# A change to a kernel

A Trainium2 kernel in Tile for eight cores. Each change is traced through the code before it is run; then its result is given, and at the end why.

## The inputs

From the reference program:

~~~python
kernel_name = 'mk_vit_tower_d1_tok_img768_r4_87a2d4'
~~~

The reference program's inputs, by name, type and shape, before any split over the cores:

~~~text
x: bfloat16 [16, 3, 96, 96]
L0_tok_proj_w: bfloat16 [192, 768]
L0_tok_proj_b: bfloat16 [192]
L0_tok_cls_token: bfloat16 [1, 1, 192]
L0_tok_pos_embedding: bfloat16 [1, 37, 192]
L0_attn_W_qkv: bfloat16 [192, 576]
L0_attn_W_proj: bfloat16 [192, 192]
L0_attn_b_proj: bfloat16 [192]
L0_attn_gamma: bfloat16 [192]
L0_attn_beta: bfloat16 [192]
L0_attn_random_features: bfloat16 [64, 16]
L0_ffn_router_w: bfloat16 [8, 192]
L0_ffn_w1: bfloat16 [8, 192, 768]
L0_ffn_w2: bfloat16 [8, 768, 192]
~~~

## The kernel

This version passes the check below.

~~~python
import numpy as np
import ml_dtypes
import concourse.bass as bass
import concourse.tile as tile
from concourse import mybir
from concourse.replica_groups import PhysicalAddress, get_dma_mask_from_physical, logical_to_physical_core_id
BF = mybir.dt.bfloat16
F32 = mybir.dt.float32
U32 = mybir.dt.uint32
AX = mybir.AxisListType
OP = mybir.AluOpType
AF = mybir.ActivationFunctionType
ET = mybir.EngineType
T = 74
NI = 37
D = 192
H = 12
E = 8
FF = 768
def input_shard_spec():
    return {"x": (("core_a", "core_b", "hbm"), None, None, None)}
def _bf16(v):
    return float(np.float32(v).astype(ml_dtypes.bfloat16))
def _selector():
    sel = np.zeros((39, T), np.float32)
    for t in range(T):
        sel[t % NI, t] = 1.0
        sel[38 if t % NI == 0 else 37, t] = 1.0
    return sel.astype(ml_dtypes.bfloat16)
def _constants():
    mask = np.zeros((128, 256), np.float32)
    for p in range(128):
        h = (p % 64) // 16
        mask[p, h * 64:(h + 1) * 64] = 1.0 if p < 64 else -0.5
    ind = np.zeros((128, 2), np.float32)
    ind[:NI, 0] = 1.0
    ind[NI:T, 1] = 1.0
    return np.concatenate([ind, mask], axis=1).astype(ml_dtypes.bfloat16)
C_IND, C_MASK, C_END = 0, 2, 258
EPS_HI = _bf16(64e-6 / 128)
EPS_LO = _bf16(64e-6 / 128 - EPS_HI)
def kernel(tc, ins, outs):
    with tc.manual_schedule(engines={ET.PE, ET.Activation, ET.DVE, ET.Pool, ET.SP}):
        _body(tc, ins, outs)
def _body(tc, ins, outs):
    nc = tc.nc
    x = ins["x"]
    proj_w, proj_b = ins["L0_tok_proj_w"], ins["L0_tok_proj_b"]
    cls, pos = ins["L0_tok_cls_token"], ins["L0_tok_pos_embedding"]
    wqkv, wproj, bproj = ins["L0_attn_W_qkv"], ins["L0_attn_W_proj"], ins["L0_attn_b_proj"]
    gamma, beta, rf = ins["L0_attn_gamma"], ins["L0_attn_beta"], ins["L0_attn_random_features"]
    rw, w1, w2 = ins["L0_ffn_router_w"], ins["L0_ffn_w1"], ins["L0_ffn_w2"]
    out = outs[0]
    V, S, G, P = nc.vector, nc.scalar, nc.gpsimd, nc.tensor
    table = nc.inline_tensor(_constants(), name="consts")
    selt = nc.inline_tensor(_selector(), name="selt")
    with tc.sbuf_pool(name="sb", bufs=1) as sb, tc.psum_pool(name="ps", bufs=1) as psp:
        def st(shape, dt, name):
            return sb.tile(shape, dt, name=name)
        def ps(bank, shape, dt, name):
            return psp.tile(shape, dt, name=name, tag=f"b{bank}")
        S.preload_act_table(AF.Abs_reciprocal_sqrt)
        x2 = st([72, 8, 6, 16], BF, "x2")
        nc.sync.dma_start(out=x2[:].rearrange("q y w z -> q (y w z)"),
                          in_=x[:].rearrange("b c (hp r py) x -> (b c hp r) (py x)", r=2, py=8))
        pw = st([96, 2, 768], BF, "pw")
        pwv = proj_w[:].rearrange("(c p) k -> p c k", p=96)
        for g in range(2):
            nc.sync.dma_start(out=pw[:, :, 384 * g:384 * g + 384], in_=pwv[:, :, 384 * g:384 * g + 384])
        wq = st([96, 2, 576], BF, "wq")
        nc.sync.dma_start(out=wq[:], in_=wqkv[:].rearrange("(c p) k -> p c k", p=96))
        con = st([128, C_END], BF, "con")
        nc.sync.dma_start(out=con[:], in_=table[:])
        rfs = st([64, 16], BF, "rfs")
        nc.sync.dma_start(out=rfs[:], in_=rf[:])
        w1s = st([128, E // 2, 3 * FF], BF, "w1s")
        w2s = st([128, 3 * E, 2 * D], BF, "w2s")
        w1v = w1[:].rearrange("(g h) (p c) f -> (h p) g (c f)", h=2, c=3)
        w2v = w2[:].rearrange("e (j p r) d -> p (e j) (r d)", p=128, r=2)
        wp = st([96, 2, D], BF, "wp")
        nc.sync.dma_start(out=wp[:], in_=wproj[:].rearrange("(c p) k -> p c k", p=96))
        rws = st([8, D], BF, "rws")
        nc.sync.dma_start(out=rws[:], in_=rw[:])
        bet = st([T, D], BF, "bet")
        gam = st([T, D], BF, "gam")
        for a, b in ((0, 1), (1, 4)):
            nc.sync.dma_start(out=w1s[:, a:b, :], in_=w1v[:, a:b, :])
            if a == 0:
                nc.sync.dma_start(out=bet[:], in_=beta[:].unsqueeze(0).to_broadcast([T, D]))
                nc.sync.dma_start(out=gam[:], in_=gamma[:].unsqueeze(0).to_broadcast([T, D]))
        for a, b in ((0, 4), (4, 8)):
            nc.sync.dma_start(out=w2s[:, 3 * a:3 * b, :], in_=w2v[:, 3 * a:3 * b, :])
        wz = st([128, 256], BF, "wz")
        V.memset(wz[:], 0.0)
        perm = st([72, 72], BF, "perm")
        pv = perm[:].rearrange("q (a r h) -> q a r h", r=2, h=6)
        V.memset(perm[:], 0.0)
        G.affine_select(out=pv, in_=pv, compare_op=OP.not_equal, fill=1.0, base=0,
                        pattern=[[-12, 6], [-1, 2], [-2, 6]], channel_multiplier=1)
        ident = st([128, 128], BF, "ident")
        V.memset(ident[:], 0.0)
        G.affine_select(out=ident[:], in_=ident[:], compare_op=OP.not_equal, fill=1.0, base=0,
                        pattern=[[-1, 128]], channel_multiplier=1)
        bias = st([39, D], BF, "bias")
        sel = st([39, T], BF, "sel")
        G.dma_start(out=bias[0:37, :], in_=pos[0])
        G.dma_start(out=sel[:], in_=selt[:])
        G.dma_start(out=bias[37:38, :], in_=proj_b[:].unsqueeze(0))
        G.dma_start(out=bias[38:39, :], in_=cls[0])
        bpr = st([97, D], BF, "bpr")
        G.dma_start(out=bpr[96:97, :], in_=bproj[:].unsqueeze(0))
        hc = st([97, D], BF, "hc")
        V.memset(hc[64:97, :], 0.0)
        xT = st([128, 6, T], BF, "xT")
        V.memset(xT[:].rearrange("p k (b n) -> p k b n", b=2)[:, :, :, 0:1], 0.0)
        dg = st([97, T], BF, "dg")
        V.memset(dg[64:97, :], 1.0)
        eps = st([T, 1], F32, "eps")
        V.memset(eps[:], 1e-5)
        ceps = st([T, 1], F32, "ceps")
        V.memset(ceps[:], D * D * 1e-5)
        iot = st([T, E], F32, "iot")
        for e in range(E):
            V.memset(iot[:, e:e + 1], float(e))
        kvs = st([128, 6, 2, 34], BF, "kvs")
        V.memset(kvs[:], 0.0)
        qps = st([128, 6, 2, 128], BF, "qps")
        V.memset(qps[:], 0.0)
        dum = ps(7, [128, 256], F32, "dum")
        def warm(n, cols=256):
            for _ in range(n):
                P.matmul(dum[:, 0:cols], wz[:, 0:128], wz[:, 0:cols], start=True, stop=True)
        warm(10)
        x2r = st([72, 6, 128], BF, "x2r")
        def reorder(op, lo, hi):
            op(x2r[:, lo:hi, :].rearrange("q w (y z) -> q w y z", y=8),
               x2[:, :, lo:hi, :].rearrange("q y w z -> q w y z"))
        reorder(S.copy, 4, 6)
        reorder(V.tensor_copy, 0, 4)
        er = st([128, 2, 128], BF, "er")
        V.memset(er[:, 0, :], EPS_HI)
        V.memset(er[:, 1, :], EPS_LO)
        pat = st([128, H, 17], BF, "pat")
        V.memset(pat[:], 0.0)
        V.memset(pat[:, :, 16:17], 1.0)
        gate = st([T, E], BF, "gate")
        acs0 = st([128, 128], BF, "acs0")
        acs1 = st([128, 128], BF, "acs1")
        V.memset(acs0[:], 0.0)
        V.memset(acs1[:], 0.0)
        hp_ = ps(0, [T, D], F32, "h")
        xtp = [ps(1 + b, [128, 6, 36], F32, f"xtp{b}") for b in range(2)]
        for w in range(6):
            for b in range(2):
                P.matmul(xtp[b][:, w, :], x2r[:, w, :], perm[:, 36 * b:36 * b + 36], start=True, stop=True)
        for b in range(2):
            dst = xT[:, :, b * NI + 1:(b + 1) * NI].rearrange("p k (h w) -> p k h w", w=6)
            src = xtp[b][:].rearrange("p w (k h) -> p k h w", h=6)
            (V.tensor_copy if b == 0 else S.copy)(dst, src)
        pwT = st([128, 6, D], BF, "pwT")
        for bank, lo, hi, op in ((3, 0, 2, V.tensor_copy), (4, 2, 3, S.copy), (5, 3, 5, V.tensor_copy), (6, 5, 6, S.copy)):
            wtp = ps(bank, [128, hi - lo, D], BF, f"wtp{lo}")
            for k in range(lo, hi):
                for c in range(2):
                    P.transpose(wtp[:, k - lo, 96 * c:96 * c + 96], pw[:, c, 128 * k:128 * k + 128], ident[0:96, 0:96])
            op(pwT[:, lo:hi, :], wtp[:])
        for k in (2, 0, 1, 3, 4, 5):
            P.matmul(hp_[:], xT[:, k, :], pwT[:, k, :], start=(k == 2), stop=False)
        P.matmul(hp_[:], sel[:], bias[:], start=False, stop=True)
        rfbig = st([128, 256], BF, "rfbig")
        rf4 = st([64, 4, 16], BF, "rf4")
        indf = st([T, 2], F32, "indf")
        vb = st([T, H, 2, 17], BF, "vb")
        wd = st([96, 2, 6, 2, 64], BF, "wd")
        for half in (1, 0):
            for r in range(2):
                G.tensor_copy(wd[:, :, 3 * half:3 * half + 3, r, :],
                              wq[:, :, 192 * half:192 * half + 192].rearrange("p c (g m) -> p c g m", g=3))
            if half == 1:
                G.tensor_copy(rf4[:], rfs[:].unsqueeze(1).to_broadcast([64, 4, 16]))
                G.tensor_copy(rfbig[64:128, :], con[64:128, C_MASK:C_MASK + 256])
        G.tensor_copy(indf[:], con[0:T, C_IND:C_IND + 2])
        G.tensor_copy(vb[:, :, :, 16], con[0:T, C_IND:C_IND + 2].unsqueeze(1).to_broadcast([T, H, 2]))
        wpm = st([96, 2], F32, "wpm")
        wpc = st([96, 2, D], BF, "wpc")
        bpm = st([97, 1], F32, "bpm")
        junk = st([97, D], BF, "junk")
        for c in range(2):
            S.activation(junk[0:96, :], wp[:, c, :], AF.Copy, scale=1.0 / D, accum_out=wpm[:, c:c + 1])
            if c == 0:
                S.activation(junk[96:97, :], bpr[96:97, :], AF.Copy, scale=1.0 / D, accum_out=bpm[96:97, :])
        for c in range(2):
            G.tensor_scalar(wpc[:, c, :], wp[:, c, :], wpm[:, c:c + 1], None, OP.subtract)
        identw = st([128, 256], BF, "identw")
        G.memset(identw[:], 0.0)
        G.affine_select(out=identw[:], in_=identw[:], compare_op=OP.not_equal, fill=1.0, base=0,
                        pattern=[[-1, 256]], channel_multiplier=1)
        id2 = st([128, 64], BF, "id2")
        G.tensor_tensor(id2[:], ident[:, 0:64], ident[:, 64:128], OP.add)
        every = st([37, 7, 2 * D], BF, "every")
        G.memset(every[:].rearrange("p r f -> p (r f)").bitcast(U32), 0)
        def scaled_transpose(bank, src, diag, name, fill=None):
            tp = ps(bank, [96, 2, T], F32, name + "_p")
            for c in range(2):
                P.matmul(tp[:, c, :], src[:, 96 * c:96 * c + 96], diag, start=True, stop=True)
            if fill is not None:
                fill()
            t = st([96, 2, T], BF, name)
            V.tensor_copy(t[:], tp[:])
            return t
        s6 = st([T, 6], F32, "s6")
        V.bn_stats(s6[:], hp_[:])
        mv = st([T, 2], F32, "mv")
        V.bn_aggr(mv[:], s6[:])
        rstd = st([T, 1], F32, "rstd")
        S.activation(rstd[:], mv[:, 1:2], AF.Abs_reciprocal_sqrt, bias=eps[:])
        S.preload_act_table(AF.Exp)
        warm(5)
        rfp = ps(5, [64, 64], F32, "rfp")
        P.matmul(rfp[:], rf4[:].rearrange("p a b -> p (a b)"), ident[0:64, 0:64], start=True, stop=True)
        rwp = ps(1, [128, 3, E], BF, "rwp")
        for c in range(3):
            for r in range(2):
                P.transpose(rwp[64 * r:64 * r + 64, c, :], rws[:, c::3], ident[0:8, 0:8])
        warm(3)
        V.tensor_scalar(hc[0:T, :], hp_[:], mv[:, 0:1], None, OP.subtract)
        V.tensor_scalar(dg[0:T, :], ident[0:T, 0:T], rstd[:], None, OP.mult)
        rwT = st([128, 3, E], BF, "rwT")
        S.activation(rwT[:], rwp[:], AF.Copy, scale=0.5)
        xnT = scaled_transpose(6, hc[0:T, :], dg[0:T, :], "xnT")
        V.tensor_tensor(rfbig[0:64, :].rearrange("p (a m) -> p a m", a=4),
                        con[0:64, C_MASK:C_MASK + 256].rearrange("p (a m) -> p a m", a=4),
                        rfp[:].unsqueeze(1).to_broadcast([64, 4, 64]), OP.mult)
        warm(3)
        qk = st([128, 6, T], BF, "qk")
        for half in (1, 0):
            qkp = ps(1 + half, [128, 3, T], F32, f"qkp{half}")
            for g in range(3):
                for c in range(2):
                    P.matmul(qkp[:, g, :], wd[:, c, 3 * half + g, :, :].rearrange("p a b -> p (a b)"), xnT[:, c, :], start=(c == 0), stop=(c == 1))
            for lo, hi in ((0, 2), (2, 3)) if half == 1 else ((0, 3),):
                sl = slice(3 * half + lo, 3 * half + hi)
                i0 = V.tensor_copy(qk[0:64, sl, :], qkp[0:64, lo:hi])
                i1 = S.activation(qk[64:128, sl, :], qkp[64:128, lo:hi], AF.Square)
                tc.declare_no_dep(i1.ins, i0.ins, reason="different PSUM quadrants")
                if lo == 2:
                    tc.declare_no_dep(i0.ins, prev.ins, reason="different PSUM quadrants")
                prev = i1
            if half == 1:
                vp = ps(6, [T, D], F32, "vp")
                for c in range(2):
                    P.matmul(vp[:], xnT[:, c, :], wq[:, c, 384:576], start=(c == 0), stop=(c == 1))
        warm(1)
        kps = st([T, FF], BF, "kps")
        kpp = [ps(3 + i, [T, 384], F32, f"kpp{i}") for i in range(2)]
        for i, col, g, f0, f1 in ((0, 0, 0, 0, 256), (0, 256, 1, 0, 128), (1, 0, 1, 128, 256), (1, 128, 2, 0, 256)):
            P.matmul(kpp[i][:, col:col + f1 - f0], qk[:, 3 + g, :], rfbig[:, f0:f1], start=True, stop=True)
        for i in range(2):
            S.activation(kps[:, 384 * i:384 * i + 384], kpp[i][:], AF.Exp)
        for b in range(2):
            V.tensor_scalar(vb[:, :, b, 0:16], vp[:].rearrange("p (h d) -> p h d", h=H), indf[:, b:b + 1], None, OP.mult)
        qpp = ps(5, [128, 6, T], F32, "qpp")
        for j in range(6):
            P.matmul(qpp[:, j, :], rfbig[:, 128 * (j % 2):128 * (j % 2) + 128], qk[:, j // 2, :], start=True, stop=True)
        for b in range(2):
            S.activation(qps[:, :, b, b * NI:(b + 1) * NI], qpp[:, :, b * NI:(b + 1) * NI], AF.Exp)
        hb = st([T, D], F32, "hb")
        V.tensor_tensor(hb[:], hp_[:], bet[:], OP.add)
        nd = ps(3, [128, H, 17], F32, "nd")
        ndf = nd[:].rearrange("p a b -> p (a b)")
        warm(2)
        for g in range(2):
            kvp = ps(1 + g, [128, 3, 2, 34], F32, f"kvp{g}")
            for j in range(3):
                P.matmul(kvp[:, j].rearrange("p a b -> p (a b)"), kps[:, 128 * (3 * g + j):128 * (3 * g + j) + 128],
                         vb[:, 2 * (3 * g + j):2 * (3 * g + j) + 2].rearrange("p h b d -> p (h b d)"), start=True, stop=True)
            if g == 1:
                for r in range(2):
                    P.matmul(ndf, er[:, r, :], pat[:].rearrange("p a b -> p (a b)"), start=(r == 0), stop=False)
            iv = []
            for r in range(2):
                op = S.copy if (g, r) == (1, 1) else V.tensor_copy
                iv.append(op(kvs[64 * r:64 * r + 64, 3 * g:3 * g + 3, :, 17 * r:17 * r + 17],
                             kvp[64 * r:64 * r + 64, :, r].rearrange("p j (b d) -> p j b d", b=2)))
            if g == 1:
                tc.declare_no_dep(iv[1].ins, iv[0].ins, reason="different PSUM quadrants")
        S.preload_act_table(AF.Abs_reciprocal_sqrt)
        V.tensor_scalar(hc[96:97, :], bpr[96:97, :], bpm[96:97, :], None, OP.subtract)
        yp = [ps(6 - i, [T, D], F32, f"yp{i}") for i in range(2)]
        warm(1)
        for j in range(6):
            for b in range(2):
                P.matmul(nd[:, 2 * j:2 * j + 2, :].rearrange("p a b -> p (a b)"), qps[:, j, b, :], kvs[:, j, b, :], start=False, stop=(j == 5 and b == 1))
        for i in range(2):
            P.matmul(yp[i][:], dg[:], hc[:], start=True, stop=False)
        warm(4)
        den = st([T, H], F32, "den")
        V.reciprocal(den[:], nd[0:T, :, 16])
        xat = st([T, H, 16], BF, "xat")
        V.tensor_tensor(xat[:], nd[0:T, :, 0:16], den[:].unsqueeze(2).to_broadcast([T, H, 16]), OP.mult)
        xap = ps(4, [96, 2, T], BF, "xap")
        for c in range(2):
            P.transpose(xap[:, c, :], xat[:, 6 * c:6 * c + 6, :].rearrange("p h d -> p (h d)"), ident[0:T, 0:T])
        warm(2)
        xa = st([96, 2, T], BF, "xa")
        V.tensor_copy(xa[:], xap[:])
        for i in range(2):
            for c in range(2):
                P.matmul(yp[i][:], xa[:, c, :], wpc[:, c, :], start=False, stop=(c == 1))
        warm(14)
        sq = st([T, D], BF, "sq")
        q2 = st([T, 1], F32, "q2")
        S.activation(sq[:], yp[0][:], AF.Square, accum_out=q2[:])
        r2 = st([T, 1], F32, "r2")
        S.activation(r2[:], q2[:], AF.Abs_reciprocal_sqrt, bias=eps[:], scale=1.0 / D)
        ya = st([T, D], F32, "ya")
        V.tensor_tensor(ya[:], yp[1][:], gam[:], OP.mult)
        h2 = st([T, D], F32, "h2")
        m3 = st([T, 1], F32, "m3")
        V.scalar_tensor_tensor(h2[:], ya[:], r2[:], hb[:], OP.mult, OP.add, accum_out=m3[:])
        sq3 = st([T, D], BF, "sq3")
        q3 = st([T, 1], F32, "q3")
        S.activation(sq3[:], h2[:], AF.Square, accum_out=q3[:])
        c3 = st([T, 1], F32, "c3")
        V.scalar_tensor_tensor(c3[:], m3[:], m3[:], ceps[:], OP.mult, OP.subtract)
        r3 = st([T, 1], F32, "r3")
        S.activation(r3[:], q3[:], AF.Abs_reciprocal_sqrt, bias=c3[:], scale=-float(D))
        S.preload_act_table(AF.Gelu_apprx_tanh)
        xm = st([T, D], BF, "xm")
        V.tensor_scalar(xm[:], h2[:], float(D), m3[:], OP.mult, OP.subtract)
        dg3 = st([T, T], BF, "dg3")
        V.tensor_scalar(dg3[:], ident[0:T, 0:T], r3[:], None, OP.mult)
        h2h = st([T, D], BF, "h2h")
        G.tensor_copy(h2h[:], h2[:])
        h2l = st([T, D], BF, "h2l")
        G.tensor_tensor(h2l[:], h2[:], h2h[:], OP.subtract)
        yt = [ps(4, [128, 2, 128], F32, "yt0"), None]
        def residual(i):
            for n, (q, h) in enumerate((q, h) for q in range(2) for h in (h2h, h2l)):
                P.matmul(yt[i][:, q, :], identw[0:T, q::2], h[:, 128 * i:128 + 64 * i], start=(n == 0), stop=False)
        xmp = ps(5, [128, 3, T], F32, "xmp")
        for c in range(3):
            for r in range(2):
                P.matmul(xmp[64 * r:64 * r + 64, c, :], xm[:, c::3], dg3[:], start=(c == 0), stop=(c == 2))
        residual(0)
        xmT = st([128, 3, T], BF, "xmT")
        V.tensor_copy(xmT[:, 0, :], xmp[:, 0, :])
        V.tensor_copy(xmT[:, 1:3, :], xmp[:, 1:3, :])
        lp = [ps(6 + r, [T, E], F32, f"lp{r}") for r in range(2)]
        hs = [st([128, 6, T], BF, f"hs{e}") for e in range(E)]
        ring = (1, 2, 0, 5, 3, 7, 1, 0)
        def up(g, between=None, at=0):
            hpp = [ps(ring[2 * g + r], [128, 6, T], F32, f"hpp{2 * g + r}") for r in range(2)]
            for c in range(3):
                for j in range(6):
                    f0 = FF * c + 256 * (j // 2) + j % 2
                    for r in range(2):
                        P.matmul(hpp[r][:, j, :], w1s[64 * r:64 * r + 64, g, f0:f0 + 256 - j % 2:2], xmT[64 * r:64 * r + 64, c, :],
                                 start=(c == 0 and j == 0), stop=(c == 2 and j == 5))
                if c == at and between is not None:
                    between()
            return hpp
        def act(e, hpp):
            S.activation(hs[e][:], hpp[e % 2][:], AF.Gelu_apprx_tanh)
        def logits():
            for c in range(3):
                for r in range(2):
                    P.matmul(lp[r][:], xmT[64 * r:64 * r + 64, c, :], rwT[64 * r:64 * r + 64, c, :], start=(c == 0), stop=(c == 2))
        up0 = up(0, logits)
        up1 = up(1)
        lg = lp[0]
        m8 = st([T, E], F32, "m8")
        V.max(m8[:], lg[:])
        i8 = st([T, E], U32, "i8")
        V.max_index(i8[:], m8[:], lg[:])
        th = st([T, E], F32, "th")
        S.activation(th[:], lp[1][:], AF.Tanh, scale=-1.0, bias=m8[:, 0:1])
        act(0, up0)
        act(1, up0)
        act(2, up1)
        act(3, up1)
        i2 = st([T, 2], F32, "i2")
        V.tensor_copy(i2[:], i8[:, 0:2])
        dn = st([T, E], F32, "dn")
        V.tensor_scalar(dn[:], th[:], 1.0, None, OP.add)
        s0 = st([T, E], F32, "s0")
        V.tensor_scalar(s0[:], iot[:], i2[:, 0:1], None, OP.is_equal)
        dr = st([T, E], F32, "dr")
        V.reciprocal(dr[:], dn[:])
        s1 = st([T, E], F32, "s1")
        V.scalar_tensor_tensor(s1[:], iot[:], i2[:, 1:2], s0[:], OP.is_equal, OP.add)
        ex = st([T, E], F32, "ex")
        es = st([T, 1], F32, "es")
        V.scalar_tensor_tensor(ex[:], th[:], 1.0, dr[:], OP.subtract, OP.mult, accum_out=es[:])
        V.scalar_tensor_tensor(gate[:], ex[:], -1.0, s1[:], OP.mult, OP.mult)
        ns = st([T, 1], F32, "ns")
        V.tensor_scalar(ns[:], es[:], -1.0, None, OP.mult)
        rs = st([T, 1], BF, "rs")
        with nc.allow_low_precision("softmax denominator at the precision of the gates"):
            V.reciprocal(rs[:], ns[:])
        gb = st([128, E, T], BF, "gb")
        def gate_rows():
            for bank, lo, hi, copy in ((2, 0, 2, V.tensor_copy), (6, 2, 8, S.copy)):
                gp = ps(bank, [128, hi - lo, T], F32, f"gbp{lo}")
                for e in range(lo, hi):
                    P.matmul(gp[:, e - lo, :], gate[:, e:e + 1].to_broadcast([T, 128]), ident[0:T, 0:T], start=True, stop=True)
                copy(gb[:, lo:hi, :], gp[:])
        up2 = up(2, gate_rows, 1)
        up3 = up(3)
        for e in range(4, 8):
            act(e, up2 if e < 6 else up3)
        hg = [st([128, 6, T], BF, f"hg{e}") for e in range(E)]
        for e in range(E):
            V.tensor_tensor(hg[e][:], hs[e][:], gb[:, e, :].unsqueeze(1).to_broadcast([128, 6, T]), OP.mult)
        acc = [ps(5 - 3 * i, [128, T], F32, f"acc{i}") for i in range(2)]
        def down0(e):
            for j in range(6):
                w, flags = w2s[:, 3 * e + j // 2, D * (j % 2):D * (j % 2) + 128], dict(start=(e == 0 and j == 0), stop=(e == E - 1 and j == 5))
                if e < 4:
                    P.matmul(acc[0][:], w, hg[e][:, j, :], **flags)
                else:
                    for r in range(2):
                        P.matmul(acc[0][64 * r:64 * r + 64, :], w[:, 64 * r:64 * r + 64], hg[e][:, j, :], **flags)
        def down1(e):
            for j in range(6):
                r = j % 2
                P.matmul(acc[1][64 * r:64 * r + 64, :], w2s[:, 3 * e + j // 2, D * r + 128:D * r + 192], hg[e][:, j, :],
                         start=(e == 0 and j < 2), stop=(e == E - 1 and j >= 4))
        for e in range(4):
            down0(e)
        for e in range(4):
            down1(e)
        rsp = ps(6, [128, T], F32, "rsp")
        for r in range(2):
            P.matmul(rsp[64 * r:64 * r + 64, :], rs[:].to_broadcast([T, 64]), ident[0:T, 0:T], start=True, stop=True)
        rsb = st([128, T], F32, "rsb")
        S.copy(rsb[:], rsp[:])
        for e in range(4, E):
            down0(e)
            if e == 4:
                down1(e)
        for e in range(5, E):
            down1(e)
        acs = [acs0, acs1]
        for i in range(2):
            V.tensor_tensor(acs[i][:, 0:T], acc[i][:], rsb[:], OP.mult)
        ot = st([37, 2, D], BF, "ot")
        yt[1] = ps(3, [128, 2, 64], F32, "yt1")
        for i, copy in ((0, V.tensor_copy), (1, S.copy)):
            if i == 1:
                residual(1)
            for q in range(2):
                P.matmul(yt[i][0:64, q, :], acs[i][:, q::2], ident[:] if i == 0 else id2[:], start=False, stop=(q == 1))
            copy(ot[:, :, 128 * i:128 + 64 * i], yt[i][0:37])
        src = ot[:].rearrange("p q d -> p (q d)")
        outv = out[:].flatten().rearrange("(r p f) -> p r f", r=8, p=37)
        nc.sync.dma_start(out=outv[:, 0, :], in_=src)
        with tc.collective(replica_groups=[list(range(8))], shared_outs=[every[:]], sems=1) as cc:
            (recv,) = cc.sems
            for arm in tc.SwitchCoreId([ET.Pool]):
                rank = arm.logical % 8
                place = [logical_to_physical_core_id(arm.logical - rank + r, arm.node_id_4, trn_type="TRN2") for r in range(8)]
                root = PhysicalAddress.from_phys(place[0])
                masks = [get_dma_mask_from_physical(p, place[0]) for p in place]
                if rank == 0:
                    cc.wait_entry_barrier(synchronizes=[every[:]])
                    cc.wait_inc(recv, sum(bin(m).count("1") for m in masks[1:]), acquire=[every[:]])
                else:
                    cc.remote_dma(every[:, rank - 1, :], src, remote_sem=recv, pid=root.pnc, routing_id=root.rid,
                                  dma_engine_mask=masks[rank])
        nc.sync.dma_start(out=outv[:, 1:8, :], in_=every[:])
~~~

## The check

Each version is built for the chip and then run in the instruction-level simulator with its race detector on. The run must end, and the outputs must be finite and agree with the reference within bounds. A version can fail by a data race, a semaphore race, a deadlock, NaN or inf, wrong values, a read of memory that it has not written, or a refusal by the build. The simulator fills memory that was never written with NaN and refuses most reads of bytes that still belong to an earlier tile. Tile gives a tile its slot at its first write; tiles of one tag take their slots in the order in which the code first writes them, while other ready work may be reordered; a deadlock over slots is found when the kernel is built.

## Change 1, to the kernel above

~~~diff
--- before.py
+++ after.py
@@ -88,7 +88,7 @@
             if a == 0:
                 nc.sync.dma_start(out=bet[:], in_=beta[:].unsqueeze(0).to_broadcast([T, D]))
                 nc.sync.dma_start(out=gam[:], in_=gamma[:].unsqueeze(0).to_broadcast([T, D]))
-        for a, b in ((0, 4), (4, 8)):
+        for a, b in ((0, 5), (5, 8)):
             nc.sync.dma_start(out=w2s[:, 3 * a:3 * b, :], in_=w2v[:, 3 * a:3 * b, :])
         wz = st([128, 256], BF, "wz")
         V.memset(wz[:], 0.0)
@@ -199,15 +199,6 @@
         G.tensor_tensor(id2[:], ident[:, 0:64], ident[:, 64:128], OP.add)
         every = st([37, 7, 2 * D], BF, "every")
         G.memset(every[:].rearrange("p r f -> p (r f)").bitcast(U32), 0)
-        def scaled_transpose(bank, src, diag, name, fill=None):
-            tp = ps(bank, [96, 2, T], F32, name + "_p")
-            for c in range(2):
-                P.matmul(tp[:, c, :], src[:, 96 * c:96 * c + 96], diag, start=True, stop=True)
-            if fill is not None:
-                fill()
-            t = st([96, 2, T], BF, name)
-            V.tensor_copy(t[:], tp[:])
-            return t
         s6 = st([T, 6], F32, "s6")
         V.bn_stats(s6[:], hp_[:])
         mv = st([T, 2], F32, "mv")
@@ -227,7 +218,11 @@
         V.tensor_scalar(dg[0:T, :], ident[0:T, 0:T], rstd[:], None, OP.mult)
         rwT = st([128, 3, E], BF, "rwT")
         S.activation(rwT[:], rwp[:], AF.Copy, scale=0.5)
-        xnT = scaled_transpose(6, hc[0:T, :], dg[0:T, :], "xnT")
+        xnp = ps(6, [96, 2, T], F32, "xnp")
+        for c in range(2):
+            P.matmul(xnp[:, c, :], hc[0:T, 96 * c:96 * c + 96], dg[0:T, :], start=True, stop=True)
+        xnT = st([96, 2, T], BF, "xnT")
+        V.tensor_copy(xnT[:], xnp[:])
         V.tensor_tensor(rfbig[0:64, :].rearrange("p (a m) -> p a m", a=4),
                         con[0:64, C_MASK:C_MASK + 256].rearrange("p (a m) -> p a m", a=4),
                         rfp[:].unsqueeze(1).to_broadcast([64, 4, 64]), OP.mult)
@@ -279,11 +274,10 @@
                     P.matmul(ndf, er[:, r, :], pat[:].rearrange("p a b -> p (a b)"), start=(r == 0), stop=False)
             iv = []
             for r in range(2):
-                op = S.copy if (g, r) == (1, 1) else V.tensor_copy
+                op = S.copy if r == 1 else V.tensor_copy
                 iv.append(op(kvs[64 * r:64 * r + 64, 3 * g:3 * g + 3, :, 17 * r:17 * r + 17],
                              kvp[64 * r:64 * r + 64, :, r].rearrange("p j (b d) -> p j b d", b=2)))
-            if g == 1:
-                tc.declare_no_dep(iv[1].ins, iv[0].ins, reason="different PSUM quadrants")
+            tc.declare_no_dep(iv[1].ins, iv[0].ins, reason="different PSUM quadrants")
         S.preload_act_table(AF.Abs_reciprocal_sqrt)
         V.tensor_scalar(hc[96:97, :], bpr[96:97, :], bpm[96:97, :], None, OP.subtract)
         yp = [ps(6 - i, [T, D], F32, f"yp{i}") for i in range(2)]
@@ -323,29 +317,34 @@
         S.activation(sq3[:], h2[:], AF.Square, accum_out=q3[:])
         c3 = st([T, 1], F32, "c3")
         V.scalar_tensor_tensor(c3[:], m3[:], m3[:], ceps[:], OP.mult, OP.subtract)
-        r3 = st([T, 1], F32, "r3")
+        r3 = st([T, 1], BF, "r3")
         S.activation(r3[:], q3[:], AF.Abs_reciprocal_sqrt, bias=c3[:], scale=-float(D))
         S.preload_act_table(AF.Gelu_apprx_tanh)
         xm = st([T, D], BF, "xm")
         V.tensor_scalar(xm[:], h2[:], float(D), m3[:], OP.mult, OP.subtract)
-        dg3 = st([T, T], BF, "dg3")
-        V.tensor_scalar(dg3[:], ident[0:T, 0:T], r3[:], None, OP.mult)
-        h2h = st([T, D], BF, "h2h")
-        G.tensor_copy(h2h[:], h2[:])
-        h2l = st([T, D], BF, "h2l")
-        G.tensor_tensor(h2l[:], h2[:], h2h[:], OP.subtract)
+        h2h = st([T, 128], BF, "h2h")
+        G.tensor_copy(h2h[:], h2[:, 0:128])
+        h2l = st([T, 128], BF, "h2l")
+        G.tensor_tensor(h2l[:], h2[:, 0:128], h2h[:], OP.subtract)
+        hpq = st([37, 2, 64], F32, "hpq")
+        for q in range(2):
+            G.dma_start(out=hpq[:, q, :], in_=h2[q::2, 128:192])
         yt = [ps(4, [128, 2, 128], F32, "yt0"), None]
-        def residual(i):
+        def residual():
             for n, (q, h) in enumerate((q, h) for q in range(2) for h in (h2h, h2l)):
-                P.matmul(yt[i][:, q, :], identw[0:T, q::2], h[:, 128 * i:128 + 64 * i], start=(n == 0), stop=False)
+                P.matmul(yt[0][:, q, :], identw[0:T, q::2], h[:, 0:128], start=(n == 0), stop=False)
         xmp = ps(5, [128, 3, T], F32, "xmp")
         for c in range(3):
             for r in range(2):
-                P.matmul(xmp[64 * r:64 * r + 64, c, :], xm[:, c::3], dg3[:], start=(c == 0), stop=(c == 2))
-        residual(0)
+                P.matmul(xmp[64 * r:64 * r + 64, c, :], xm[:, c::3], ident[0:T, 0:T], start=(c == 0), stop=(c == 2))
+        xmu = st([128, 3, T], BF, "xmu")
+        V.tensor_copy(xmu[:], xmp[:])
+        r3p = ps(3, [128, T], F32, "r3p")
+        P.matmul(r3p[:], r3[:].to_broadcast([T, 128]), ident[0:T, 0:T], start=True, stop=True)
+        residual()
         xmT = st([128, 3, T], BF, "xmT")
-        V.tensor_copy(xmT[:, 0, :], xmp[:, 0, :])
-        V.tensor_copy(xmT[:, 1:3, :], xmp[:, 1:3, :])
+        V.tensor_tensor(xmT[:, 0, :], xmu[:, 0, :], r3p[:], OP.mult)
+        V.tensor_tensor(xmT[:, 1:3, :], xmu[:, 1:3, :], r3p[:].unsqueeze(1).to_broadcast([128, 2, T]), OP.mult)
         lp = [ps(6 + r, [T, E], F32, f"lp{r}") for r in range(2)]
         hs = [st([128, 6, T], BF, f"hs{e}") for e in range(E)]
         ring = (1, 2, 0, 5, 3, 7, 1, 0)
@@ -446,12 +445,13 @@
             V.tensor_tensor(acs[i][:, 0:T], acc[i][:], rsb[:], OP.mult)
         ot = st([37, 2, D], BF, "ot")
         yt[1] = ps(3, [128, 2, 64], F32, "yt1")
-        for i, copy in ((0, V.tensor_copy), (1, S.copy)):
-            if i == 1:
-                residual(1)
+        for i in range(2):
             for q in range(2):
-                P.matmul(yt[i][0:64, q, :], acs[i][:, q::2], ident[:] if i == 0 else id2[:], start=False, stop=(q == 1))
-            copy(ot[:, :, 128 * i:128 + 64 * i], yt[i][0:37])
+                P.matmul(yt[i][0:64, q, :], acs[i][:, q::2], ident[:] if i == 0 else id2[:], start=(i == 1 and q == 0), stop=(q == 1))
+            if i == 0:
+                S.copy(ot[:, :, 0:128], yt[0][0:37])
+            else:
+                V.tensor_tensor(ot[:, :, 128:192], yt[1][0:37], hpq[:], OP.add)
         src = ot[:].rearrange("p q d -> p (q d)")
         outv = out[:].flatten().rearrange("(r p f) -> p r f", r=8, p=37)
         nc.sync.dma_start(out=outv[:, 0, :], in_=src)
~~~

### Trace

1. Hunks in order.
 - The `w2s` load is split at expert 5 instead of 4.
 - `scaled_transpose` is removed and written inline as `xnp` (tag b6) and `xnT`.
 - The `(g, r) == (0, 1)` copy out of `kvp0` (bank 1) moves to the Scalar engine, and `declare_no_dep` now covers g = 0.
 - `r3` becomes BF. `dg3` goes. `h2h`/`h2l` shrink to 128 columns. `hpq` [37,2,64] F32 is filled by two Pool DMAs.
 - `xmp` is multiplied by `ident`; `xmu` and `r3p` (tag b3) are new; `xmT` is a product.
 - In the tail, `yt[1]` gets a real `start`, its residual is added by the Vector engine, and the `yt0` copy moves to Scalar.

2. `w2s` has 3E = 24 middle rows. The slices are 0:15 and 15:24, which cover 24 with no overlap, and `w2v` is sliced identically. `down0` and `down1` read row `3 * e + j // 2`, at most 23. Every row is loaded before its reader under the same tile name. This one closes.

3. Inline transpose. The only printed caller was `xnT = scaled_transpose(6, ...)` with no `fill`. The new lines issue the same two matmuls with `hc[0:T, 96c:96c+96]` and `dg[0:T, :]`, in bank 6, followed by the same `V.tensor_copy`. On b6 the order stays `wtp5`, `xnp`, `vp`, `yp0`, `lp0`. Nothing else differs.

4. `kvs` copies. For g = 0, r = 0 the Vector engine reads `kvp[0:64, :, 0]`; for r = 1 Scalar reads `kvp[64:128, :, 1]`, both in bank 1. Can the two collide once the dependency is dropped? The partitions are quadrants 0–1 against 2–3, and the Trainium skill's PSUM page says that accesses of two engines to different quadrants of one bank run clean. Their writes are to `kvs[0:64, 0:3, :, 0:17]` and `kvs[64:128, 0:3, :, 17:34]`, which are disjoint in partition. Only the edge between these two instructions is removed; each still has its own edge from the `kvp` matmuls and to the matmuls reading `kvs[:, j, b, :]`. For g = 1 the bank is 2, so it does not meet bank 1. The next holder of b1 is `hpp0`, whose slot waits for both readers. Scalar reaches this copy after the `qps` Exps, whose inputs (`qpp`) are earlier on the PE queue, so no cycle forms.

5. `r3` in BF. It is written by `S.activation(r3[:], q3[:], ...)` with no accumulator output. Is the build's low-precision guard needed, as with `rs`? That guard wraps a `V.reciprocal`; other plain activations such as `kps` write BF without one. The builder's check itself is not printed, so it remains a small risk. As an operand, `r3[:].to_broadcast([T, 128])` has the form of `gate[:, e:e + 1].to_broadcast([T, 128])`, and both matmul operands are BF. Contraction is T = 74 and the output is [128, 74] F32, 296 bytes, within one bank.

6. Values of `xmT`. Formerly the product was xm × bf16(r3), taken in the matmul through a BF `dg3`, then rounded to BF. Now `xmp` = xm through identity, so the copy to BF `xmu` is exact. `r3p` holds bf16(r3) on all 128 partitions, with column t holding token t. Column t of `xmu[:, c, :]` is token t as well, so the product matches the old one. The shapes are [128,74] by [128,74], and [128,2,74] by a broadcast of [128,1,74]. Each instruction has one PSUM input, which is allowed.

7. `xmp` flags. `start=(c == 0)` for each r clears quadrants 2r and 2r+1 of bank 5; c = 1 and c = 2 find clear bits in fresh columns and overwrite. Every element is written once. Nothing accumulates wrongly.

8. Slots on b3. First writes run `wtp0`, `kpp0`, `nd`, `r3p`, `hpp4` (ring[4] = 3), `yt1`. `r3p` waits for the `nd` readers `den` and `xat`, both earlier. `hpp4` waits for the two `xmT` products, which precede `up(2)`. `r3p` is on PE after the `xmp` matmuls and needs Scalar's `r3`, which needs `q3` and `c3`. Vector's order is `c3`, `xm`, `xmu`, `xmT`: `xmu` needs `xmp`, and `xmT` needs `r3p`. `c3` stands before `xmu`, so no loop appears.

9. Bank 4 and the residual. `h2h` and `h2l` [74,128] feed `h[:, 0:128]` with 128 columns of `identw`; the output is [128,128] per q. The first has start, and both q accumulate hi + lo. `yt0` stays open until the tail while no other b4 tile exists. PE waits for Pool's `h2l`, which depends only on `h2`.

10. `hpq`. For q = 0, `h2[0::2, 128:192]` takes partitions 0, 2, …, 72; for q = 1, partitions 1, 3, …, 73; both give 37 rows of 64 F32. Is a partition step of two legal here? The one-row rule of the skill's SBUF page is for compute engines. The DMA page takes partitions from dim 0 and objects only to later dims stepping partitions; here dim 0 does the stepping. There is no cast. The output view gives row p, slot q the token 2p + q, which matches `identw[0:T, q::2]`. Both halves are written before the final add, which waits on the two DMAs. `h2` is never rewritten. The two DMAs precede the collective on Pool, with the waits left to the framework.

11. Tail for `yt[1]`. At i = 1, q = 0 `start` is true and clears bank 3 on partitions 0–63. q = 1 writes columns 64:128 with clear bits, so it overwrites rather than adding to old `hpp4` sums. Output is [64,64] from `acs1[:, q::2]` and `id2`. The add reads `yt[1][0:37]` and `hpq`, both [37,2,64]. For i = 0 `start` is false and the sum lands on the residual as before. The columns of `ot` are 0:128 from Scalar and 128:192 from Vector, disjoint, and the output DMA reads both. Space changes by under 1 KiB per partition.

12. Weighing. No printed line leads to a race, a cycle or a changed value. The riskiest new access is the strided `h2[q::2, 128:192]` DMA, closed by dim 0 carrying the partitions and by `hpq[:, q, :]` matching 37 rows. Next is the BF `r3`, whose value equals the old BF `dg3` diagonal. The forecast is a pass, with a residual chance of a builder refusal.

Verdict before the run: it passes the check (chance of passing: 86 in 100).

### Result

The version passed the check.

## Why change 1 passed

A near version was refused by the build:

~~~text
AssertionError: tensor_tensor: in0 and in1 cannot both be in PSUM; an instruction reads at most one non-scalar input from PSUM (copy one to SBUF first)
~~~

From that version to this one:

~~~diff
--- before.py
+++ after.py
@@ -200,13 +200,9 @@
         every = st([37, 7, 2 * D], BF, "every")
         G.memset(every[:].rearrange("p r f -> p (r f)").bitcast(U32), 0)
-        def rows(bank, m, vec, name):
-            rp = ps(bank, [m, T], F32, name)
-            P.matmul(rp[:], vec.to_broadcast([T, m]), ident[0:T, 0:T], start=True, stop=True)
-            return rp
         s6 = st([T, 6], F32, "s6")
         V.bn_stats(s6[:], hp_[:])
         mv = st([T, 2], F32, "mv")
         V.bn_aggr(mv[:], s6[:])
-        rstd = st([T, 1], BF, "rstd")
+        rstd = st([T, 1], F32, "rstd")
         S.activation(rstd[:], mv[:, 1:2], AF.Abs_reciprocal_sqrt, bias=eps[:])
         S.preload_act_table(AF.Exp)
@@ -218,16 +214,14 @@
             for r in range(2):
                 P.transpose(rwp[64 * r:64 * r + 64, c, :], rws[:, c::3], ident[0:8, 0:8])
+        warm(3)
         V.tensor_scalar(hc[0:T, :], hp_[:], mv[:, 0:1], None, OP.subtract)
-        rstp = rows(7, 96, rstd[:], "rstp")
-        rstf = st([T, 1], F32, "rstf")
-        G.tensor_copy(rstf[:], rstd[:])
-        G.tensor_scalar(dg[0:T, :], ident[0:T, 0:T], rstf[:], None, OP.mult)
+        V.tensor_scalar(dg[0:T, :], ident[0:T, 0:T], rstd[:], None, OP.mult)
         rwT = st([128, 3, E], BF, "rwT")
         S.activation(rwT[:], rwp[:], AF.Copy, scale=0.5)
         xnp = ps(6, [96, 2, T], F32, "xnp")
         for c in range(2):
-            P.matmul(xnp[:, c, :], hc[0:T, 96 * c:96 * c + 96], ident[0:T, 0:T], start=True, stop=True)
+            P.matmul(xnp[:, c, :], hc[0:T, 96 * c:96 * c + 96], dg[0:T, :], start=True, stop=True)
         xnT = st([96, 2, T], BF, "xnT")
-        V.tensor_tensor(xnT[:], xnp[:], rstp[:].unsqueeze(1).to_broadcast([96, 2, T]), OP.mult)
+        V.tensor_copy(xnT[:], xnp[:])
         V.tensor_tensor(rfbig[0:64, :].rearrange("p (a m) -> p a m", a=4),
                         con[0:64, C_MASK:C_MASK + 256].rearrange("p (a m) -> p a m", a=4),
@@ -344,9 +338,12 @@
             for r in range(2):
                 P.matmul(xmp[64 * r:64 * r + 64, c, :], xm[:, c::3], ident[0:T, 0:T], start=(c == 0), stop=(c == 2))
-        r3p = rows(3, 128, r3[:], "r3p")
+        xmu = st([128, 3, T], BF, "xmu")
+        V.tensor_copy(xmu[:], xmp[:])
+        r3p = ps(3, [128, T], F32, "r3p")
+        P.matmul(r3p[:], r3[:].to_broadcast([T, 128]), ident[0:T, 0:T], start=True, stop=True)
         residual()
         xmT = st([128, 3, T], BF, "xmT")
-        V.tensor_tensor(xmT[:, 0, :], xmp[:, 0, :], r3p[:], OP.mult)
-        V.tensor_tensor(xmT[:, 1:3, :], xmp[:, 1:3, :], r3p[:].unsqueeze(1).to_broadcast([128, 2, T]), OP.mult)
+        V.tensor_tensor(xmT[:, 0, :], xmu[:, 0, :], r3p[:], OP.mult)
+        V.tensor_tensor(xmT[:, 1:3, :], xmu[:, 1:3, :], r3p[:].unsqueeze(1).to_broadcast([128, 2, T]), OP.mult)
         lp = [ps(6 + r, [T, E], F32, f"lp{r}") for r in range(2)]
         hs = [st([128, 6, T], BF, f"hs{e}") for e in range(E)]
~~~

The riskiest place is `xmT`, because both of its natural inputs start in PSUM: `xmp` in bank 5 and the new row broadcast `r3p` in bank 3. `V.tensor_copy(xmu[:], xmp[:])` keeps it right. It evacuates the first factor to SBUF, so both `V.tensor_tensor(xmT...` lines take one PSUM input, `r3p`.

The near version had no `xmu`. Its `rows` helper returned a PSUM tile, and it multiplied PSUM by PSUM in two places: `xnT` from `xnp` and `rstp`, and `xmT` from `xmp` and `r3p`. The message gives the rule, at most one non-scalar PSUM input per instruction, but names no tensors. The `xnT` line is likely the pair it stopped at, since it is written first. The passing version returns to `dg` inside the `xnp` matmul there, and adds `xmu` for `xmT`.

The Trainium skill's PSUM page adds that trn2 reads a second PSUM tensor input as zeros without an error; not run here.

The copy costs no accuracy: `xm` is BF and passes through `ident`, so BF `xmu` holds it exactly, and BF `r3` carries the rounding that `dg3` gave. The tail add keeps the same rule, with `yt[1]` in PSUM and `hpq` in SBUF.

The trace in hindsight. The forecast was right. Step 6 decided it: "Each instruction has one PSUM input, which is allowed", the very rule the near version broke, though step 12 ranked the `hpq` DMA and BF `r3` above it.

Step 12 is false at "No printed line leads to a race, a cycle or a changed value": columns 128:192 formerly added the BF pair `h2h` + `h2l` and now add F32 `h2` through `hpq`, a tiny and sound difference.

Step 3's bank 6 list omits the later `gbp2` and `rsp`, with no effect.

The result settles step 5's doubt: the build accepts the BF `r3` activation output. It also settles step 10's strided `h2[q::2, 128:192]` DMA in the simulator; the chip is not run. Step 10 left the DMA waits to the framework.

To carry over. When a scale folded into a matmul operand becomes an elementwise multiply of two matmul results, check which memory each Vector input lives in: at most one non-scalar input may be in PSUM, so the other must be copied to SBUF first.
